# A change to a kernel

A Trainium2 kernel in raw Bass. Each change is traced through the code before it is run; then its result is given, and at the end why.

## The inputs

From the reference program:

~~~python
kernel_name = 'mk_audio_tower_d2_tok_audfeat512_r4_a16ca2'
~~~

The reference program's inputs, by name, type and shape:

~~~text
x: float32 [8, 64, 750]
L0_tok_weight: float32 [128, 64, 9]
L0_tok_bias: float32 [128]
L0_attn_delta_w: float32 [128, 128]
L0_attn_qkv_w: float32 [128, 128]
L0_attn_g1: float32 [16]
L0_attn_g2: float32 [16]
L0_attn_g3: float32 [16]
L0_ffn_Wg: float32 [128, 16]
L0_ffn_bg: float32 [16]
L0_ffn_We: float32 [16, 128, 128]
L0_ffn_be: float32 [16, 128]
L1_attn_Wq: float32 [128, 128]
L1_attn_Wk: float32 [128, 128]
L1_attn_Wv: float32 [128, 128]
L1_attn_Wb: float32 [128, 128]
L1_attn_Wo: float32 [128, 128]
L1_attn_ln_g: float32 [128]
L1_attn_ln_b: float32 [128]
L1_ffn_W_hash: float32 [4, 128]
L1_ffn_W1: float32 [64, 128, 512]
L1_ffn_b1: float32 [64, 512]
L1_ffn_W2: float32 [64, 512, 128]
L1_ffn_b2: float32 [64, 128]
~~~

## The kernel

This version passes the check below. Parts that the changes do not touch are left out, as marked.

~~~python
import numpy as np
import concourse.bass as bass
from concourse import mybir
from contextlib import ExitStack
FP32 = mybir.dt.float32
BF16 = mybir.dt.bfloat16
I32 = mybir.dt.int32
ALU = mybir.AluOpType
ACT = mybir.ActivationFunctionType
AX = mybir.AxisListType
B, CIN, L = 8, 64, 750
D, H, F = 128, 8, 16
TT, NT = 125, 6
NTILES = B * NT
HALF = L // 2
# ... lines 16 to 18 left out
G = 2
# ... lines 20 to 35 left out
    def sbuf(self, name, shape, dt=FP32):
        return self.stack.enter_context(self.nc.sbuf_tensor(f"{self.stage}_{name}", shape, dt))
# ... lines 38 to 40 left out
def convolution(nc, io, h, stats, psum, ident):
    with Memory(nc, "conv") as m:
# ... lines 43 to 52 left out
        with nc.Block() as block:
# ... lines 54 to 68 left out
            def _(pe):
                pe.wait_ge(loaded, 80)
                pe.wait_ge(padded, 4)
                with pe.Fori(0, B // 2) as i:
                    for u in range(2):
                        pe.wait_ge(conv_free, 2 * i + (u + 1))
                        for half in range(2):
                            for j in range(PAIRS):
                                rows = 128 if j < PAIRS - 1 else 64
                                mm = nc.tensor.matmul(
                                    psum[2 * u + half][:, 0:HALF], wconv[0:rows, j, :],
                                    xpad[0:rows, bass.ds(2 * i + u, 1), half * HALF + 2 * j:half * HALF + 2 * j + HALF],
                                    start=(j == 0), stop=(j == PAIRS - 1))
                        mm.then_inc(conv_ready, 1)
                    for u in range(2):
                        pe.wait_ge(hT_ready, 2 * (2 * i + u) + 2)
                        pe.wait_ge(turned_free, 2 * i + (u + 1))
                        for t in range(NT):
                            mm = nc.tensor.transpose(psum[4 + 2 * u + t // 3][0:TT, (t % 3) * D:(t % 3 + 1) * D],
                                                     hT[:, u, t * TT:(t + 1) * TT], ident[:])
                        mm.then_inc(turned_ready, 1)
            @block.scalar
            def _(act):
                act.sem_inc(conv_free, 2)
                with act.Fori(0, B // 2) as i:
                    for u in range(2):
                        act.wait_ge(conv_ready, 2 * i + (u + 1))
                        act.wait_ge(hT_free, 2 * i + (u + 1))
                        for half in range(2):
                            ins = nc.scalar.activation(hT[:, u, half * HALF:(half + 1) * HALF],
                                                       psum[2 * u + half][:, 0:HALF], ACT.Identity, bias=cbias[:])
# ... lines 100 to 123 left out
class Chain:
    def __init__(self, eng, sem, base=0, anchor=None):
        self.eng, self.sem, self.base, self.n, self.anchor = eng, sem, base, 0, anchor
    def add(self, ins):
        ins.then_inc(self.sem, 1)
        self.n += 1
    def settle(self):
        self.eng.wait_ge(self.sem, self.base + self.n)
        if self.anchor is not None:
            self.eng.sem_inc(self.anchor, 1)
    def link(self, ins):
        self.add(ins)
        self.settle()
def spread(scalars, n):
    rows, tiles = scalars.shape
    return scalars.unsqueeze(2).broadcast_to([rows, tiles, n])
# ... lines 140 to 148 left out
    chain.link(nc.vector.scalar_tensor_tensor(out=var, in0=tmp, scalar=0.25, in1=var, op0=ALU.mult, op1=ALU.add))
# ... lines 150 to 173 left out
def head_vectors(nc, io, h, mean, rstd, n3, dmax, pieces_dram, psum, ident, block_ones):
    with Memory(nc, "heads") as m:
# ... lines 176 to 202 left out
        def two_banks(bank):
            return [psum[bank][:, 0:HALF], psum[bank + 1][:, 0:HALF]]
        def split(eng, chain, source, rest, out, first):
            high, middle, low = (out[:, first + k, :] for k in range(PIECES))
# ... lines 207 to 210 left out
        with nc.Block() as block:
# ... lines 212 to 227 left out
            def _(pe):
                pe.wait_ge(setup, 1)
                with pe.Fori(0, B // 2) as i:
                    for u in range(2):
                        pe.wait_ge(xn_ready, 2 * i + (u + 1))
                        pe.wait_ge(dmax_ready, 2 * i + (u + 1))
                        for t in range(NT):
                            mm = nc.tensor.transpose(psum[4 * u + t // 3][:, (t % 3) * TT:(t % 3 + 1) * TT],
                                                     xn[0:TT, u, t, :], ident[0:TT, 0:TT])
                        mm.then_inc(xnT_psum, 1)
                    for u in range(2):
                        pe.wait_ge(xnT_ready, 2 * (2 * i + u) + 2)
                        pe.wait_ge(n3_ready, 2 * i + (u + 1))
                        for half in range(2):
                            mm = nc.tensor.matmul(psum[4 * u + 2 + half][:, 0:HALF], wT[:],
                                                  xnT[:, u, half * HALF:(half + 1) * HALF], start=True, stop=True)
                        mm.then_inc(w_psum, 1)
                    for u in range(2):
                        pe.wait_ge(sq_ready, 2 * (2 * i + u) + 2)
                        for half in range(2):
                            mm = nc.tensor.matmul(psum[4 * u + half][:, 0:HALF], block_ones[:],
                                                  sq[:, u, half * HALF:(half + 1) * HALF], start=True, stop=True)
                        mm.then_inc(ms_psum, 1)
                    for u in range(2):
                        pe.wait_ge(n_ready, 2 * i + (u + 1))
                        for t in range(NT):
                            mm = nc.tensor.transpose(psum[4 * u + 2 + t // 3][0:TT, (t % 3) * D:(t % 3 + 1) * D],
                                                     nT[:, u, t * TT:(t + 1) * TT], ident[:])
                        mm.then_inc(n3_psum, 1)
                        pe.wait_ge(n2_ready, 2 * i + (u + 1))
                        for half in range(2):
                            mm = nc.tensor.matmul(psum[4 * u + half][:, 0:HALF], bound_w[:],
                                                  sq[:, u, half * HALF:(half + 1) * HALF], start=True, stop=True)
                        mm.then_inc(bound_psum, 1)
            @block.scalar
            def _(act):
                act.wait_ge(setup, 1)
                with act.Fori(0, B // 2) as i:
                    for u in range(2):
                        act.wait_ge(xnT_psum, 2 * i + (u + 1))
                        for half in range(2):
                            nc.scalar.activation(xnT[:, u, half * HALF:(half + 1) * HALF],
                                                 psum[4 * u + half][:, 0:HALF], ACT.Identity).then_inc(xnT_ready, 1)
                    for u in range(2):
                        act.wait_ge(w_psum, 2 * i + (u + 1))
                        for half in range(2):
                            nc.scalar.activation(sq[:, u, half * HALF:(half + 1) * HALF],
                                                 psum[4 * u + 2 + half][:, 0:HALF], ACT.Square).then_inc(sq_ready, 1)
                    for u in range(2):
                        act.wait_ge(ms_psum, 2 * i + (u + 1))
                        for half in range(2):
                            nc.scalar.activation(rms[:, u, half * HALF:(half + 1) * HALF],
                                                 psum[4 * u + half][:, 0:HALF], ACT.Sqrt, bias=eps[:]).then_inc(rms_ready, 1)
# ... lines 281 to 292 left out
                        pool.sem_inc(nT_free, 1)
            @block.vector
            def _(dve):
                setup_chain = Chain(dve, dve_chain)
                dve.wait_ge(loaded, 64)
                dve.sem_inc(dmax_ready, 2)
                dve.sem_inc(n3_ready, 2)
                setup_chain.link(nc.vector.memset(eps[:], RMS_EPS))
                setup_chain.link(nc.vector.tensor_tensor(wT[:], wT[:], wTd[:], ALU.add))
                setup_chain.link(nc.vector.tensor_tensor(pcol[:], gcols[:, 0:1], gcols[:, 1:2], ALU.mult))
                setup_chain.link(nc.vector.tensor_scalar(pcol[:], pcol[:], F ** -0.5, None, ALU.mult))
                setup_chain.link(nc.vector.tensor_scalar(pabs[:], pcol[:], -1.0, None, ALU.mult))
                setup_chain.link(nc.vector.tensor_tensor(pabs[:], pabs[:], pcol[:], ALU.max))
                setup_chain.link(nc.vector.tensor_scalar(bound_w[:], block_ones[:], pabs[:], float(F), ALU.mult, ALU.mult))
                dve.sem_inc(setup, 1)
                with dve.Fori(0, B // 2) as i:
                    chain = Chain(dve, dve_chain, setup_chain.n + i * 24)
                    for u in range(2):
                        for t in range(NT):
                            col = (2 * i + u) * NT + t
                            chain.add(nc.vector.tensor_scalar(
                                xn[0:TT, u, t, :], h[0:TT, bass.ds(col, 1), :], mean[0:TT, bass.ds(col, 1)],
                                rstd[0:TT, bass.ds(col, 1)], ALU.subtract, ALU.mult))
                        chain.settle()
                        dve.sem_inc(xn_ready, 1)
                    for u in range(2):
                        dve.wait_ge(rms_ready, 2 * (2 * i + u) + 2)
                        chain.link(nc.vector.reciprocal(rms[:, u, :], rms[:, u, :]))
                        dve.wait_ge(nT_free, 2 * i + (u + 1))
                        for half in range(2):
                            cols = slice(half * HALF, (half + 1) * HALF)
                            ins = nc.vector.tensor_tensor(nT[:, u, cols], psum[4 * u + 2 + half][:, 0:HALF],
                                                          rms[:, u, cols], ALU.mult)
                            chain.add(ins)
                        chain.settle()
                        dve.sem_inc(n_ready, 1)
                        nc.vector.tensor_tensor(sq[:, u, :], nT[:, u, :], nT[:, u, :], ALU.mult).then_inc(n2_ready, 1)
                    for u in range(2):
                        dve.wait_ge(pieces_free, 2 * i + (u + 1))
                        split(nc.vector, chain, nT[:, u, :], rest[:, 0, u, :], pieces[:, u], 0).then_inc(a_split, 1)
                        dve.wait_ge(n3_psum, 2 * i + (u + 1))
                        for k in range(2):
                            ins = nc.vector.tensor_tensor(
                                n3[0:TT, bass.ds((2 * i + u) * NT + 3 * k, 3), :],
                                psum[4 * u + 2 + k][0:TT, 0:3 * D].rearrange("p (t d) -> p t d", d=D),
                                g3row[0:TT, :].unsqueeze(1).broadcast_to([TT, 3, D]), ALU.mult)
                        ins.then_inc(n3_ready, 1)
                        dve.wait_ge(bound_psum, 2 * i + (u + 1))
                        for half in range(2):
                            ins = nc.vector.tensor_reduce(dmax2[:, bass.ds(2 * (2 * i + u) + half, 1)],
                                                          psum[4 * u + half][:, 0:HALF], AX.X, ALU.max)
                        ins.then_inc(dmax_ready, 1)
                        dve.wait_ge(a_split, 2 * i + (u + 1))
                    assert chain.n == 24
                dve.wait_ge(dmax_ready, B + 2)
                nc.vector.tensor_reduce(dmax[:], dmax2[:].rearrange("p (b k) -> p b k", k=2), AX.X, ALU.max).then_inc(setup, 1)
def attention(nc, io, h, stats, n3, dmax, pieces_dram, psum_banks, psum, ident, ones):
    EBUFS = 3
    with Memory(nc, "att") as m:
        piece_a = m.sbuf("piece_a", [KROWS, G, 4, L], BF16)
        piece_b = m.sbuf("piece_b", [KROWS, G, 4, L], BF16)
        w2 = m.sbuf("w2", [128, G, D])
        w2d = m.sbuf("w2d", [128, G, D])
        head_start = m.sbuf("head_start", [128, H])
        dsel = m.sbuf("dsel", [128, B, H])
        guard = m.sbuf("guard", [128, B * H])
        e = m.sbuf("e", [128, EBUFS, 4, L])
        z = m.sbuf("z", [128, EBUFS, 4])
# ... lines 361 to 366 stand in the diff
        guard_psum = m.sem("guard_psum")
        ab_ready = [m.sem(f"ab_ready{g}") for g in range(G)]
        ab_free = [m.sem(f"ab_free{g}") for g in range(G)]
        att_ready, att_free, e_ready, e_free = (m.sem(s) for s in ("att_ready", "att_free", "e_ready", "e_free"))
        values_ready, scales_ready, scaleT_psum, scaleT_free = (
            m.sem(s) for s in ("values_ready", "scales_ready", "scaleT_psum", "scaleT_free"))
        y_psum, y_free, ys_ready, out_psum, out_free = (
            m.sem(s) for s in ("y_psum", "y_free", "ys_ready", "out_psum", "out_free"))
        dve_chain, dve_done = m.sem("dve_chain"), m.sem("dve_done")
# ... lines 376 to 381 stand in the diff
            with eng.Fori(1, B) as b:
                body(b, False)
        with nc.Block() as block:
            @block.sync
            def _(sp):
                sp.dma_start(w2[:], io["w_qkv_rows"]).then_inc(loaded, 16)
                sp.dma_start(w2d[:], io["w_delta_rows"]).then_inc(loaded, 16)
                sp.dma_start(head_start[:], io["head_start"]).then_inc(loaded, 16)
                with sp.Fori(0, B) as b:
                    for g in range(G):
                        sp.wait_ge(ab_free[g], b + 1)
                        for dst, which in ((piece_a, [0, 0, 1, 1, 0, 2]), (piece_b, [3, 4, 3, 4, 5, 3])):
                            for k, piece in enumerate(which):
                                src = pieces_dram[bass.ds(b, 1), piece, g * 64:(g + 1) * 64, :]
                                sp.dma_start(dst[k * F:(k + 1) * F, g, :, :],
                                             src.rearrange("o (q f) t -> f (o q) t", f=F)).then_inc(ab_ready[g], 16)
            @block.tensor
            def _(pe):
                pe.wait_ge(setup, 1)
                nc.tensor.matmul(psum[6][:, 0:B * H], ones[:], dsel[:].rearrange("p b h -> p (b h)"),
                                 start=True, stop=True).then_inc(guard_psum, 1)
                pe.sem_inc(ab_free[0], 1)
                pe.sem_inc(ab_free[1], 1)
                pe.wait_ge(setup, 2)
                def scores(b, s, q):
                    g, j = divmod(s, NT)
                    if j == 0 and q == 0:
                        pe.wait_ge(ab_ready[g], 192 * b + 192)
                    pe.wait_ge(att_free, 4 * SETS * b + (4 * s + q + 1))
                    for half in range(2):
                        mm = nc.tensor.matmul(psum[2 * (q % 2) + half][0:TT, 0:HALF],
                                              piece_a[:, g, q, j * TT:(j + 1) * TT],
                                              piece_b[:, g, q, half * HALF:(half + 1) * HALF], start=True, stop=True)
                    mm.then_inc(att_ready, 1)
                    if j == NT - 1 and q == 3:
                        pe.wait_ge(att_ready, 4 * SETS * b + (4 * s + q + 1))
                        pe.sem_inc(ab_free[g], 1)
                def weigh(b, s, k):
                    j = s % NT
                    half, lo, hi = CUTS[k]
                    if j == 0:
                        if k % 2 == 1:
                            lo = hi
                        else:
# ... lines 426 to 496 stand in the diff
                                e[0:TT, s % EBUFS, q, :].rearrange("p (a t) -> p a t", a=2),
                                psum_banks[0:TT, 2 * (q % 2):2 * (q % 2) + 2, 0:HALF], ACT.Exp,
                                bias=guard[0:TT, bass.ds(H * b + 4 * g + q, 1)],
                                accum_out=z[0:TT, s % EBUFS, q:q + 1]).then_inc(att_free, 1)
            @block.vector
            def _(dve):
                chain = Chain(dve, dve_chain)
                dve.wait_ge(loaded, 48)
                chain.link(nc.vector.memset(scales[:], 1.0))
                chain.link(nc.vector.tensor_tensor(w2[:], w2[:], w2d[:], ALU.add))
                chain.link(nc.vector.tensor_tensor(dsel[:], dmax[:].unsqueeze(2).broadcast_to([128, B, H]),
                                                   head_start[:].unsqueeze(1).broadcast_to([128, B, H]), ALU.mult))
# ... lines 509 to 515 stand in the diff
                    dve.wait_ge(scaleT_psum, G * b + (g + 1))
                    for half in range(2):
                        chain.add(nc.vector.tensor_copy(scaleT[:, half * HALF:(half + 1) * HALF],
# ... lines 519 to 531 stand in the diff
                    dve.wait_ge(out_psum, b + 1)
                    for k in range(2):
                        rows = h[0:TT, bass.ds(b * NT + 3 * k, 3), :]
                        chain.add(nc.vector.tensor_tensor(rows, rows, psum[6 + k][0:TT, 0:3 * D].rearrange(
                            "p (t d) -> p t d", d=D), ALU.add))
                    chain.settle()
                    dve.sem_inc(out_free, 1)
                def statistics(b, chain):
                    for t in range(NT):
                        chain.add(nc.vector.bn_stats(stats[0:TT, bass.ds(b * NT + t, 1), :],
                                                     h[0:TT, bass.ds(b * NT + t, 1), :]))
                    chain.settle()
                def weights(b, s, chain):
# ... lines 545 to 551 stand in the diff
                    z_inv = rz[0:TT, slot, :].unsqueeze(2).broadcast_to([TT, 4, F])
                    chain.link(nc.vector.tensor_tensor(values[0:TT, slot, :, 1, :], v, z_inv, ALU.mult))
                    dve.sem_inc(values_ready, 1)
                    chain.link(nc.vector.tensor_copy(scales[0:TT, g, j, :, 0, :], z_inv))
                    dve.sem_inc(scales_ready, 1)
                counted = []
# ... lines 558 to 575 stand in the diff
                    else:
                        assert chain.n == per_batch
                end_of_batch = 2 + 2 + 2 + NT
                per_batch = 4 * SETS + 4 + end_of_batch
                batches(dve, body)
# ... lines 581 to 587 stand in the diff
    for t in range(NT):
        col = batch * NT + t
        chain.add(nc.vector.tensor_scalar(
            xn[0:TT, t, :], h[0:TT, bass.ds(col, 1), :], mean[0:TT, bass.ds(col, 1)],
            rstd[0:TT, bass.ds(col, 1)], ALU.subtract, ALU.mult))
    chain.settle()
def expert_of_batch(nc, io, h, stats, mean, rstd, psum, ident, ones):
    NE = 16
    with Memory(nc, "expert_of_batch") as m:
        xn = m.sbuf("xn", [128, 2, NT, D])
        xnT = m.sbuf("xnT", [128, B, L])
        sums = m.sbuf("sums", [128, B, 2])
        wg = m.sbuf("wg", [128, NE])
        bg = m.sbuf("bg", [1, NE])
        scores = m.sbuf("scores", [1, B, NE])
        best = m.sbuf("best", [1, B])
        picks = m.sbuf("picks", [1, B, NE])
        countdown = m.sbuf("countdown", [1, NE])
        gate = m.sbuf("gate", [1, B])
        index = m.sbuf("index", [1, B], I32)
        gates = m.sbuf("gates", [128, B])
        w_sel = m.sbuf("w_sel", [128, B, D])
        b_sel = m.sbuf("b_sel", [1, B, D])
        w_gated = m.sbuf("w_gated", [128, 2, D])
        b_gated = m.sbuf("b_gated", [1, 2, D])
        xT = m.sbuf("xT", [128, 2, L])
        loaded, xn_ready, xnT_psum, xnT_ready, scores_psum = (
            m.sem(s) for s in ("loaded", "xn_ready", "xnT_psum", "xnT_ready", "scores_psum"))
        dve_chain, exp_in, exp_out, index_ready, picked, gates_psum = (
            m.sem(s) for s in ("dve_chain", "exp_in", "exp_out", "index_ready", "picked", "gates_psum"))
        gates_ready, gated_ready, xT_ready, xT_free, y_psum, y_free = (
            m.sem(s) for s in ("gates_ready", "gated_ready", "xT_ready", "xT_free", "y_psum", "y_free"))
        with nc.Block() as block:
            @block.sync
            def _(sp):
                sp.dma_start(wg[:], io["moe0_wg"]).then_inc(loaded, 16)
                sp.dma_start(bg[:], io["moe0_bg"]).then_inc(loaded, 16)
                sp.dma_start(countdown[:], io["countdown"]).then_inc(loaded, 16)
                sp.wait_ge(index_ready, 1)
                for b in range(B):
                    e = sp.value_load(index[0:1, b:b + 1], min_val=0, max_val=NE - 1)
                    sp.dma_start(w_sel[:, b, :], io["moe0_we"][bass.ds(e, 1), :, :].rearrange("o p n -> p (o n)")
                                 ).then_inc(picked, 16)
                    sp.dma_start(b_sel[:, b, :], io["moe0_be"][bass.ds(e, 1), :]).then_inc(picked, 16)
            @block.tensor
            def _(pe):
                with pe.Fori(0, B // 2) as i:
                    for u in range(2):
                        pe.wait_ge(xn_ready, 2 * i + (u + 1))
                        pe.wait_ge(xT_free, 2 * i + (u + 1))
                        for t in range(NT):
                            mm = nc.tensor.transpose(psum[2 * u + t // 3][:, (t % 3) * TT:(t % 3 + 1) * TT],
                                                     xn[0:TT, u, t, :], ident[0:TT, 0:TT])
                        mm.then_inc(xnT_psum, 1)
                pe.wait_ge(xnT_ready, 2 * B)
                pe.wait_ge(loaded, 48)
                for b in range(B):
                    for half in range(2):
                        mm = nc.tensor.matmul(psum[4][0:1, b * NE:(b + 1) * NE], sums[:, b, half:half + 1], wg[:],
                                              start=(half == 0), stop=(half == 1))
                mm.then_inc(scores_psum, 1)
                pe.wait_ge(gates_ready, 1)
                nc.tensor.matmul(psum[5][:, 0:B], ones[0:1, :], gate[:], start=True, stop=True).then_inc(gates_psum, 1)
                with pe.Fori(0, B // 2) as i:
                    for u in range(2):
                        pe.wait_ge(gated_ready, 2 * i + (u + 1))
                        pe.wait_ge(xT_ready, 2 * i + (u + 1))
                        pe.wait_ge(y_free, 2 * i + (u + 1))
# ... lines 656 to 660 left out
                        mm.then_inc(y_psum, 1)
            @block.scalar
            def _(act):
                act.sem_inc(xT_free, 2)
                with act.Fori(0, B // 2) as i:
                    for u in range(2):
                        act.wait_ge(xnT_psum, 2 * i + (u + 1))
                        for half in range(2):
                            nc.scalar.activation(
                                xnT[:, bass.ds(2 * i + u, 1), half * HALF:(half + 1) * HALF],
                                psum[2 * u + half][:, 0:HALF], ACT.Identity,
# ... lines 672 to 676 left out
                nc.scalar.activation(picks[:], scores[:], ACT.Exp).then_inc(exp_out, 1)
                with act.Fori(0, B // 2) as i:
                    for u in range(2):
                        act.wait_ge(y_free, 2 * i + (u + 1))
# ... lines 681 to 684 left out
            def _(dve):
# ... lines 686 to 712 left out
                dve.sem_inc(y_free, 2)
                after = NTILES + chain.n
                with dve.Fori(0, B // 2) as i:
                    chain = Chain(dve, dve_chain, after + 2 * (4 + NT) * i)
                    for u in range(2):
# ... lines 718 to 722 left out
                        chain.settle()
                        dve.sem_inc(gated_ready, 1)
                    for u in range(2):
                        dve.wait_ge(y_psum, 2 * i + (u + 1))
# ... lines 727 to 730 left out
                        chain.settle()
                        dve.sem_inc(y_free, 1)
# ... lines 733 to 735 left out
                        chain.settle()
                    assert chain.n == 2 * (4 + NT)
C = 10
SUB = C // 2
# ... lines 740 to 742 left out
def delta_projections(nc, io, h, mean, rstd, kq_all, v_all, beta, k_rows_dram, psum, ident):
    with Memory(nc, "proj") as m:
# ... lines 745 to 756 left out
        with nc.Block() as block:
# ... lines 758 to 771 left out
            def _(pe):
                pe.wait_ge(s["loaded"], 64)
                with pe.Fori(0, B) as b:
                    pe.wait_ge(s["xn_ready"], b + 1)
                    pe.wait_ge(s["kT_taken"], 2 * b + 2)
                    for t in range(NT):
                        mm = nc.tensor.transpose(psum[t // 3][:, (t % 3) * TT:(t % 3 + 1) * TT],
                                                 xn[0:TT, t, :], ident[0:TT, 0:TT])
# ... lines 780 to 792 left out
                    for which in range(2):
                        pe.wait_ge(s["v_taken" if which == 0 else "b_taken"], b + 1)
                        base = 5 if which == 0 else 0
                        for t in range(NT):
                            mm = nc.tensor.transpose(psum[base + t // 3][:, (t % 3) * TT:(t % 3 + 1) * TT],
                                                     kqn[0:TT, t, which * D:(which + 1) * D], ident[0:TT, 0:TT])
                        mm.then_inc(s["kT_psum"], 1)
            @block.scalar
            def _(act):
                act.sem_inc(s["kT_taken"], 2)
                with act.Fori(0, B) as b:
                    act.wait_ge(s["xnT_psum"], b + 1)
                    for half in range(2):
                        nc.scalar.activation(xnT[:, half * HALF:(half + 1) * HALF], psum[half][:, 0:HALF],
# ... lines 807 to 817 left out
                    for which in range(2):
                        act.wait_ge(s["kT_psum"], 2 * b + which + 1)
                        base = 5 if which == 0 else 0
                        for half in range(2):
                            nc.scalar.activation(turned[:, which, half * HALF:(half + 1) * HALF],
                                                 psum[base + half][:, 0:HALF], ACT.Identity).then_inc(s["kT_ready"], 1)
# ... lines 824 to 828 left out
            def _(dve):
                with dve.Fori(0, B) as b:
# ... lines 831 to 843 left out
                    chain.settle()
# ... lines 845 to 853 left out
                    chain.settle()
# ... lines 855 to 860 left out
                    chain.settle()
                    assert chain.n == 15
def triangular_coefficients(nc, kq_all, beta, coef_dram, psum, block_sum):
    with Memory(nc, "coef") as m:
# ... lines 865 to 881 left out
        with nc.Block() as block:
# ... lines 883 to 925 left out
            def _(dve):
                first = Chain(dve, s["dve_chain"])
                first.add(nc.vector.memset(inv[:], 0.0))
                first.add(nc.vector.memset(neg[:], 0.0))
                first.settle()
                for t in range(SUB):
                    first.add(nc.vector.memset(inv[:, :, :, t, t], 1.0))
                first.settle()
                dve.sem_inc(s["dots_free"], RING)
                def batch(b, base):
                    chain = Chain(dve, s["dve_chain"], base)
                    dve.wait_ge(s["cross_free"], b + 1)
                    for n, (d, width, lo, hi) in enumerate(groups):
# ... lines 939 to 952 left out
                        at = t0 * SUB + s0
                        dst = cross[:, lo:hi, at:at + (s1 - s0 - 1) * (SUB + 1) + 1:SUB + 1]
# ... lines 955 to 958 left out
                    chain.settle()
# ... lines 960 to 967 left out
                    chain.settle()
# ... lines 969 to 976 left out
                    for part in range(2):
                        beta_s = beta[:, bass.ds(b, 1), :].rearrange("p o (c t) -> p (o c) t", t=C)[:, :, part * SUB:(part + 1) * SUB]
                        at = 2 * SUB * SUB * part
                        chain.add(nc.vector.tensor_tensor(
                            out[:, :, at:at + SUB * SUB].rearrange("p c (t s) -> p c t s", s=SUB), inv[:, :, part],
                            beta_s.unsqueeze(2).broadcast_to([128, NCH, SUB, SUB]), ALU.mult))
                    chain.settle()
# ... lines 984 to 987 left out
                with dve.Fori(0, B) as b:
                    assert batch(b, first.n + per * b) == per
# ... lines 990 to 992 left out
def delta_rule(nc, io, kq_all, v_all, u_all, o_all, k_rows_dram, coef_dram, psum_banks, psum):
    with Memory(nc, "delta") as m:
# ... lines 995 to 1021 left out
        def own(x):
            return slice(x * BS, (x + 1) * BS)
# ... lines 1024 to 1030 left out
        with nc.Block() as block:
            @block.sync
            def _(sp):
                sp.dma_start(masks[:], io["pair_masks"]).then_inc(loaded, 16)
                def body(c, u, first, turn, half, uses):
# ... lines 1036 to 1046 left out
            def _(pool):
                def body(c, u, first, turn, half, uses):
# ... lines 1049 to 1051 left out
                    if not first:
# ... lines 1053 to 1062 left out
            def _(pe):
# ... lines 1064 to 1074 left out
                def residuals(c, u, x):
# ... lines 1076 to 1079 left out
                    for b in range(x * BS, (x + 1) * BS):
                        for w in range(4):
                            rows = slice(32 * w, 32 * w + 32)
# ... lines 1083 to 1085 left out
                def add_updates(c, u, x, turn):
# ... lines 1087 to 1089 left out
                    for b in range(x * BS, (x + 1) * BS):
                        for w in range(4):
                            rows = slice(32 * w, 32 * w + C)
# ... lines 1093 to 1099 left out
                def body(c, u, first, turn, half, uses):
                    residuals(c, u, 0)
                    if not first:
# ... lines 1103 to 1108 left out
            def _(act):
# ... lines 1110 to 1128 left out
                def body(c, u, first, turn, half, uses):
                    if not first:
# ... lines 1131 to 1136 left out
            def _(dve):
# ... lines 1138 to 1141 left out
                def body(c, u, first, turn, half, uses):
                    chain = Chain(dve, dve_chain, STREAMS * SOLVE * c + 1)
                    for x in range(STREAMS):
# ... lines 1145 to 1154 left out
                        def residual(out, lo, hi):
                            return nc.vector.tensor_tensor(
                                out, v_all[:, bass.ds(c, 1), b, lo:hi].rearrange("p o b t -> p (o b) t"),
                                psum[RING * x + u][:, 2 * C * BS * x:2 * C * BS * (x + 1)].rearrange(
                                    "p (b a) -> p b a", a=2 * C)[:, :, lo:hi], ALU.subtract)
                        chain.add(residual(r_x, 0, SUB))
                        chain.link(residual(terms[:, :, :, SUB], SUB, C))
# ... lines 1162 to 1174 left out
def within_chunks(nc, kq_all, u_all, o_all, psum, block_sum):
    BUFS = C // 2
    with Memory(nc, "within") as m:
# ... lines 1178 to 1189 left out
        with nc.Block() as block:
# ... lines 1191 to 1218 left out
            def _(dve):
                dve.sem_inc(s["dots_free"], BANKS)
                with dve.Fori(0, B) as b:
# ... lines 1222 to 1238 left out
                    chain.settle()
                    assert chain.n == 2 * len(groups)
def delta_output(nc, io, h, stats, mean, rstd, o_all, psum, ident, ones):
    with Memory(nc, "output") as m:
# ... lines 1243 to 1256 left out
        with nc.Block() as block:
# ... lines 1258 to 1262 left out
            def _(pe):
# ... lines 1264 to 1266 left out
                with pe.Fori(0, B // 2) as i:
                    for u in range(2):
                        pe.wait_ge(s["oT_ready"], 2 * i + (u + 1))
                        pe.wait_ge(s["o_free"], 2 * i + (u + 1))
                        for t in range(NT):
                            mm = nc.tensor.transpose(psum[2 * u + t // 3][0:TT, (t % 3) * D:(t % 3 + 1) * D],
                                                     oT[:, u, t * TT:(t + 1) * TT], ident[:])
# ... lines 1274 to 1302 left out
            def _(dve):
# ... lines 1304 to 1315 left out
                with dve.Fori(0, B // 2) as i:
                    chain = Chain(dve, s["dve_chain"], before + 2 * NT * i)
                    for u in range(2):
# ... lines 1319 to 1322 left out
                        chain.settle()
# ... lines 1324 to 1332 left out
                with dve.Fori(0, B // 2) as i:
                    chain = Chain(dve, s["dve_chain"], before + 2 * (1 + 2 * NT) * i)
                    for u in range(2):
# ... lines 1336 to 1344 left out
                        chain.settle()
# ... lines 1346 to 1349 left out
                        chain.settle()
# ... lines 1351 to 1356 left out
FCH = DFF // D
# ... lines 1358 to 1373 left out
def route(nc, io, h, mean, rstd, xn, weight, slot_in, slot_out, psum, ident, ones):
    with Memory(nc, "route") as m:
# ... lines 1376 to 1398 left out
        with nc.Block() as block:
# ... lines 1400 to 1405 left out
            def _(pe):
                pe.wait_ge(s["loaded"], 48)
                for g in range(NTILES // 3):
# ... lines 1409 to 1411 left out
                    for t in range(3):
                        mm = nc.tensor.transpose(psum[g % 2][:, t * TT:(t + 1) * TT], xn[0:TT, 3 * g + t, :],
                                                 ident[0:TT, 0:TT])
# ... lines 1415 to 1430 left out
                for k in range(NTILES // per_bank):
                    out = psum[k][0:TT, :].rearrange("p (t e) -> p t e", e=NEXP)
                    tiles = slice(k * per_bank, (k + 1) * per_bank)
                    nc.tensor.matmul(out, earlier16[0:TT, 0:TT], both[0:TT, tiles, :], start=True, stop=False)
                    pe.wait_ge(s["prior_ready"], 1)
                    mm = nc.tensor.matmul(out, ones16[0:TT, 0:TT], prior[0:TT, tiles, :], start=False, stop=True)
# ... lines 1437 to 1446 left out
            def _(dve):
# ... lines 1448 to 1469 left out
                chain.settle()
# ... lines 1471 to 1478 left out
                for a in range(ACTIVE):
                    for k in range(NTILES // per_bank):
                        tiles = slice(k * per_bank, (k + 1) * per_bank)
                        chain.add(nc.vector.tensor_tensor(
                            product[0:TT, tiles, :], psum[k][0:TT, :].rearrange("p (t e) -> p t e", e=NEXP),
                            hot[0:TT, a, tiles, :], ALU.mult))
                    chain.settle()
# ... lines 1486 to 1492 left out
                chain.settle()
# ... lines 1494 to 1514 left out
def experts(nc, io, slots_dram, y_dram, psum, ident):
    U = 4
    with Memory(nc, "experts") as m:
        w1 = m.sbuf("w1", [128, U, DFF])
        w2 = m.sbuf("w2", [128, U, FCH, D])
# ... lines 1520 to 1528 left out
        names = "turned_psum xT_ready inner_psum inner_ready y_psum y_ready y_free"
# ... lines 1530 to 1534 left out
        with nc.Block() as block:
            @block.sync
            def _(sp):
                sp.dma_start(b1[:], io["moe1_b1"]).then_inc(biases, 16)
                sp.dma_start(b2[:], io["moe1_b2"].partition_broadcast(128)).then_inc(biases, 16)
                def load(e, u):
                    sp.dma_start(x[0:HP, u], rows(slots_dram, e)).then_inc(got[u], 16)
                    sp.dma_start(w1[:, u, :], w1_of(e)).then_inc(got[u], 16)
                    sp.dma_start(w2[:, u], w2_of(e)).then_inc(got[u], 16)
                for u in range(U):
                    load(u, u)
                with sp.Fori(0, ROUNDS - 1) as i:
                    for u in range(U):
                        sp.wait_ge(s["y_psum"], U * i + (u + 1) + 2)
                        load(U * (i + 1) + u, u)
            @block.gpsimd
            def _(pool):
                with pool.Fori(0, ROUNDS) as i:
                    for u in range(U):
# ... lines 1554 to 1556 left out
                        pool.sem_inc(s["y_free"], 1)
            @block.tensor
            def _(pe):
                def first(i, u):
# ... lines 1561 to 1563 left out
                    for k in range(2):
                        mm = nc.tensor.transpose(psum[4 + u % 2][:, k * HP:(k + 1) * HP], x[0:HP, u, k, :],
                                                 ident[0:HP, 0:HP])
# ... lines 1567 to 1572 left out
                def second(i, u):
                    e = U * i + u
                    pe.wait_ge(s["y_ready"], e + 1)
                    for k in range(2):
                        for j in range(FCH):
                            pe.wait_ge(s["inner_ready"], FCH * e + (j + 1) + FCH)
                            mm = nc.tensor.matmul(psum[6 + u % 2][0:HP, k * D:(k + 1) * D],
                                                  inner[:, u % 2, j, k * HP:(k + 1) * HP], w2[:, u, j, :],
                                                  start=(j == 0), stop=(j == FCH - 1))
                    mm.then_inc(s["y_psum"], 1)
                first(0, 0)
                with pe.Fori(0, ROUNDS - 1) as i:
                    for u in range(U):
                        if u < U - 1:
                            first(i, u + 1)
                        else:
                            first(i + 1, 0)
                        second(i, u)
                for u in range(U):
                    if u < U - 1:
                        first(ROUNDS - 1, u + 1)
                    second(ROUNDS - 1, u)
            @block.scalar
            def _(act):
                act.sem_inc(s["inner_ready"], FCH)
                act.wait_ge(biases, 32)
                with act.Fori(0, ROUNDS) as i:
                    for u in range(U):
                        e = U * i + u
                        act.wait_ge(s["y_psum"], e + 1)
# ... lines 1603 to 1608 left out
            def _(dve):
# ... lines 1610 to 1612 left out
                dve.sem_inc(s["y_psum"], 2)
                dve.sem_inc(s["y_free"], U)
# ... lines 1615 to 1619 left out
                def biased(i, u):
                    e = U * i + u
                    dve.wait_ge(s["y_psum"], e + 1 + 2)
                    dve.wait_ge(s["y_free"], e + 1)
# ... lines 1624 to 1639 left out
def combine(nc, h, weight, slot_out, y_dram, out):
    R = 4
    with Memory(nc, "combine") as m:
# ... lines 1643 to 1646 left out
        with nc.Block() as block:
# ... lines 1648 to 1668 left out
            def _(sp):
                for g in range(NTILES // NT):
                    sp.wait_ge(used, NT * (g + 1))
                    tiles = slice(g * NT, (g + 1) * NT)
                    sp.dma_start(out_tiles[:, tiles, :], h[0:TT, tiles, :]).then_inc(stored, 16)
                sp.wait_ge(stored, 16 * (NTILES // NT))
def tower(nc, io, out):
# ... lines 1676 to 1680 left out
    with Memory(nc, "tower") as m:
# ... lines 1682 to 1685 left out
        ident = m.sbuf("ident", [128, 128])
        ones = m.sbuf("ones", [128, 128])
        banks = m.stack.enter_context(nc.psum_tensor("tower_banks", [128, 8, 512], FP32))
        psum = [banks[:, i, :] for i in range(8)]
        load_constants(nc, "constants", [(ident, io["ident"]), (ones, io["ones"])])
        zero_slots(nc, slots_dram)
        convolution(nc, io, h, stats, psum, ident)
        layernorm_scalars(nc, "ln1", stats, mean, rstd)
        with Memory(nc, "attention_values") as a:
# ... lines 1695 to 1698 left out
            head_vectors(nc, io, h, mean, rstd, n3, dmax, pieces_dram, psum, ident, block_ones)
            attention(nc, io, h, stats, n3, dmax, pieces_dram, banks, psum, ident, ones)
        layernorm_scalars(nc, "ln2", stats, mean, rstd)
        expert_of_batch(nc, io, h, stats, mean, rstd, psum, ident, ones)
        layernorm_scalars(nc, "ln3", stats, mean, rstd)
        with Memory(nc, "delta_values") as a:
# ... lines 1705 to 1708 left out
            with Memory(nc, "delta_rates") as r:
                beta = r.sbuf("beta", [128, B, L])
                delta_projections(nc, io, h, mean, rstd, kq_all, v_all, beta, k_rows_dram, psum, ident)
# ... lines 1712 to 1716 left out
            delta_output(nc, io, h, stats, mean, rstd, o_all, psum, ident, ones)
        layernorm_scalars(nc, "ln4", stats, mean, rstd)
        with Memory(nc, "routing") as a:
# ... lines 1720 to 1723 left out
            route(nc, io, h, mean, rstd, xn, weight, slot_in, slot_out, psum, ident, ones)
            dispatch(nc, xn, slot_in, slots_dram)
            experts(nc, io, slots_dram, y_dram, psum, ident)
# ... lines 1727 to 1736 left out
def kernel(**inputs):
# ... lines 1738 to 1741 left out
    def head_rows(w):
        return np.repeat(w.reshape(G, 4, 1, F, D), 2, axis=2).reshape(G, 128, D).transpose(1, 0, 2)
    taps = given["L0_tok_weight"].transpose(1, 2, 0)
    partition = np.arange(128)
    arrays = {
# ... lines 1747 to 1760 left out
        "ident": np.eye(128, dtype=f32), "ones": np.ones((128, 128), f32),
# ... lines 1762 to 1776 left out
~~~

## The check

Each version is built for the chip and then run in the instruction-level simulator with its race detector on. The run must end, and the outputs must be finite and agree with the reference within bounds. A version can fail by a data race, a semaphore race, a deadlock, NaN or inf, wrong values, a read of memory that it has not written, or a refusal by the build. The simulator fills memory that was never written with NaN and refuses most reads of bytes that still belong to an earlier tile.

## Change 1, to the kernel above

~~~diff
--- before.py
+++ after.py
@@ -361,6 +361,7 @@
         rz = m.sbuf("rz", [128, EBUFS, 4])
         values = m.sbuf("values", [128, EBUFS, 4, 2, F])
         scales = m.sbuf("scales", [128, G, NT, 4, 2, F])
+        first_exp = m.sbuf("first_exp", [1, 1])
         scaleT = m.sbuf("scaleT", [128, L])
         ys = m.sbuf("ys", [128, G, L])
         loaded, setup = m.sem("loaded"), m.sem("setup")
@@ -376,6 +377,7 @@
         gate = m.sem("gate")
         SETS = G * NT
         assert SETS % EBUFS == 0
+        LAG = 6
         CUTS = [(0, 0, 188), (0, 188, HALF), (1, 0, 188), (1, 188, HALF)]
         def batches(eng, body):
             body(0, True)
@@ -426,71 +428,72 @@
                             hi = HALF
                     if k == 0:
                         pe.wait_ge(values_ready, SETS * b + (s + 1))
-                        if j == 0:
-                            pe.wait_ge(y_free, G * b + (s // NT + 1))
+                    if k % 2 == 0 and j == 0:
+                        pe.wait_ge(y_free, 2 * G * b + (2 * (s // NT) + half + 1))
                     for q in range(4 if hi > lo else 0):
                         mm = nc.tensor.matmul(psum[4 + half][32 * q:32 * q + 32, lo:hi],
                                               values[0:TT, s % EBUFS, q, :, :].rearrange("p a f -> p (a f)"),
                                               e[0:TT, s % EBUFS, q, half * HALF + lo:half * HALF + hi],
                                               start=(j == 0), stop=(j == NT - 1), skip_group_check=True)
-                    if k == (3 if j > 0 else 2):
+                    if k % 2 == (1 if j > 0 else 0):
                         mm.then_inc(e_free, 1)
-                        if j == NT - 1:
-                            pe.wait_ge(e_free, SETS * b + (s + 1 + EBUFS))
-                            pe.sem_inc(y_psum, 1)
-                def turn_scales(b, g, tiles):
-                    if tiles[0] == 0:
+                    if k % 2 == 1 and j == NT - 1:
+                        pe.wait_ge(e_free, 2 * (SETS * b + s + EBUFS) + half + 1)
+                        pe.sem_inc(y_psum, 1)
+                def turn_scales(b, g, t):
+                    if t == 0:
                         pe.wait_ge(scales_ready, SETS * b + (g + 1) * NT)
                         pe.wait_ge(out_free, (G + 1) * b + (g + 1))
-                    for t in tiles:
-                        mm = nc.tensor.transpose(psum[6 + t // 3][:, (t % 3) * TT:(t % 3 + 1) * TT],
-                                                 scales[0:TT, g, t, :, :, :].rearrange("p q a f -> p (q a f)"),
-                                                 ident[0:TT, 0:TT])
-                    if tiles[-1] == NT - 1:
+                    mm = nc.tensor.transpose(psum[6 + t // 3][:, (t % 3) * TT:(t % 3 + 1) * TT],
+                                             scales[0:TT, g, t, :, :, :].rearrange("p q a f -> p (q a f)"),
+                                             ident[0:TT, 0:TT])
+                    if t == NT - 1:
                         mm.then_inc(scaleT_psum, 1)
-                def project(b, t):
-                    if t == 0:
-                        pe.wait_ge(ys_ready, G * b + G)
+                def project(b, n):
+                    t, g = divmod(n, G)
+                    if n == 0:
+                        pe.wait_ge(ys_ready, 2 * G * b + 2 * G)
                         pe.wait_ge(out_free, (G + 1) * b + (G + 1))
-                    for g in range(G):
-                        mm = nc.tensor.matmul(psum[6 + t // 3][0:TT, (t % 3) * D:(t % 3 + 1) * D],
-                                              ys[:, g, t * TT:(t + 1) * TT], w2[:, g, :],
-                                              start=(g == 0), stop=(g == G - 1))
-                    if t == NT - 1:
+                    mm = nc.tensor.matmul(psum[6 + t // 3][0:TT, (t % 3) * D:(t % 3 + 1) * D],
+                                          ys[:, g, t * TT:(t + 1) * TT], w2[:, g, :],
+                                          start=(g == 0), stop=(g == G - 1))
+                    if n == G * NT - 1:
                         mm.then_inc(out_psum, 1)
                 def body(b, first):
                     for s in range(SETS):
                         for q in range(4):
                             scores(b, s, q)
-                            n = 4 * s + q - 5
+                            n = 4 * s + q - LAG
                             if n >= 0:
                                 weigh(b, n // 4, n % 4)
                             elif not first:
                                 weigh(b - 1, SETS + n // 4, n % 4)
-                            if s % NT == 0 and q > 0:
-                                if s == NT:
-                                    turn_scales(b, 0, [2 * q - 2, 2 * q - 1])
-                                elif not first:
-                                    turn_scales(b - 1, 1, [2 * q - 2, 2 * q - 1])
-                            at = 4 * s + q - 9
+                            at = 4 * s + q - 1
+                            if 4 * NT <= at < 4 * NT + NT:
+                                turn_scales(b, 0, at - 4 * NT)
                             if 0 <= at < NT and not first:
+                                turn_scales(b - 1, 1, at)
+                            at = 4 * s + q - LAG - 4
+                            if 0 <= at < G * NT and not first:
                                 project(b - 1, at)
                 batches(pe, body)
-                for n in range(4 * SETS - 5, 4 * SETS):
+                for n in range(4 * SETS - LAG, 4 * SETS):
                     weigh(B - 1, n // 4, n % 4)
-                turn_scales(B - 1, 1, list(range(NT)))
                 for t in range(NT):
-                    project(B - 1, t)
+                    turn_scales(B - 1, 1, t)
+                for n in range(G * NT):
+                    project(B - 1, n)
             @block.scalar
             def _(act):
                 act.wait_ge(setup, 2)
                 act.sem_inc(att_free, 2)
-                act.sem_inc(e_free, EBUFS)
+                act.sem_inc(e_free, 2 * EBUFS)
                 act.wait_ge(loaded, 48)
+                nc.scalar.activation(first_exp[:], guard[0:1, 0:1], ACT.Exp)
                 with act.Fori(0, B) as b:
                     for s in range(SETS):
                         g = s // NT
-                        act.wait_ge(e_free, SETS * b + (s + 1))
+                        act.wait_ge(e_free, 2 * (SETS * b + s) + 2)
                         for q in range(4):
                             pass_gate(act, att_ready, 4 * SETS * b + (4 * s + q + 1), gate)
                             nc.scalar.activation(
@@ -509,7 +512,7 @@
                 dve.sem_inc(setup, 1)
                 dve.wait_ge(guard_psum, 1)
                 chain.link(nc.vector.tensor_scalar(guard[:], psum[6][:, 0:B * H], -1.0, None, ALU.mult))
-                dve.sem_inc(y_free, 1)
+                dve.sem_inc(y_free, 2)
                 dve.sem_inc(out_free, 1)
                 dve.sem_inc(setup, 1)
                 def turned_scales(b, g, chain):
@@ -519,13 +522,11 @@
                                                         psum[6 + half][:, 0:HALF]))
                     chain.settle()
                     dve.sem_inc(out_free, 1)
-                def scaled(b, g, chain):
-                    dve.wait_ge(y_psum, G * b + (g + 1))
-                    for half in range(2):
-                        cols = slice(half * HALF, (half + 1) * HALF)
-                        chain.add(nc.vector.tensor_tensor(ys[:, g, cols], psum[4 + half][:, 0:HALF],
-                                                          scaleT[:, cols], ALU.mult))
-                    chain.settle()
+                def scaled(b, g, half, chain):
+                    dve.wait_ge(y_psum, 2 * (G * b + g) + half + 1)
+                    cols = slice(half * HALF, (half + 1) * HALF)
+                    chain.link(nc.vector.tensor_tensor(ys[:, g, cols], psum[4 + half][:, 0:HALF],
+                                                       scaleT[:, cols], ALU.mult))
                     dve.sem_inc(y_free, 1)
                     dve.sem_inc(ys_ready, 1)
                 def residual(b, chain):
@@ -545,7 +546,7 @@
                     g, j = divmod(s, NT)
                     dve.wait_ge(att_free, 4 * SETS * b + (4 * s + 4 + 2))
                     v = n3[0:TT, bass.ds(b * NT + j, 1), g * 64:(g + 1) * 64].rearrange("p o (q f) -> p (o q) f", f=F)
-                    dve.wait_ge(e_free, SETS * b + (s + 1))
+                    dve.wait_ge(e_free, 2 * (SETS * b + s) + 2)
                     slot = s % EBUFS
                     chain.add(nc.vector.tensor_copy(values[0:TT, slot, :, 0, :], v))
                     chain.link(nc.vector.reciprocal(rz[0:TT, slot, :], z[0:TT, slot, :]))
@@ -558,18 +559,15 @@
                 def body(b, first):
                     chain = Chain(dve, dve_done) if first else Chain(dve, dve_done, counted[0] + per_batch * (b - 1))
                     for s in range(SETS):
-                        if s == NT:
-                            turned_scales(b, 0, chain)
-                        if s == 0 and not first:
-                            turned_scales(b - 1, 1, chain)
+                        group_end = (b, 0) if s == NT else (b - 1, 1) if s == 0 and not first else None
+                        if group_end:
+                            turned_scales(*group_end, chain)
+                            scaled(*group_end, 0, chain)
                         weights(b, s, chain)
-                        if s == NT:
-                            scaled(b, 0, chain)
-                        if s == 0 and not first:
-                            scaled(b - 1, 1, chain)
-                        if s == 3 and not first:
+                        if group_end:
+                            scaled(*group_end, 1, chain)
+                        if s == 5 and not first:
                             residual(b - 1, chain)
-                        if s == 4 and not first:
                             statistics(b - 1, chain)
                     if first:
                         counted.append(chain.n)
@@ -581,7 +579,8 @@
                 assert counted[0] == per_batch - end_of_batch
                 chain = Chain(dve, dve_done, counted[0] + per_batch * (B - 1))
                 turned_scales(B - 1, 1, chain)
-                scaled(B - 1, 1, chain)
+                scaled(B - 1, 1, 0, chain)
+                scaled(B - 1, 1, 1, chain)
                 residual(B - 1, chain)
                 statistics(B - 1, chain)
 def normalized_tiles(nc, dve, chain, xn, h, mean, rstd, batch):
~~~

### Trace

1. Hunks in order.
   - New tile `first_exp` [1,1] FP32; new constant `LAG = 6` (the weigh lag was 5).
   - `weigh`: `y_free` is waited per half, `e_free` is incremented per half, `y_psum` is incremented per half (banks 4 and 5).
   - `turn_scales`: one transpose per call (banks 6 and 7), `scaleT_psum` at `t == NT - 1`.
   - `project`: one matmul per call, with `ys_ready` counted as 4 per batch.
   - PE `body`: new call positions `at = 4 * s + q - 1` and `4 * s + q - LAG - 4`; tail loops rewritten.
   - ACT: `e_free` seeded with 6, an extra Exp into `first_exp`, wait `2 * (SETS * b + s) + 2`.
   - DVE: `y_free` seeded with 2, `scaled` per half, `e_free` wait rescaled, `scaled` half 0 moved before `weights` and half 1 after it, `residual` and `statistics` moved to s == 5.

2. `first_exp`: is `guard` written before it is read? ACT has passed `act.wait_ge(setup, 2)`. DVE issues the second `dve.sem_inc(setup, 1)` after `chain.link` on `guard`, which settles. ScalarE may read and write SBUF, and nothing else touches the new 4 bytes. The operand is legal and the read is ordered.

3. `e_free` counts. The seed is 6 and each set adds 2. For j > 0 the increments are at k=1 and k=3; for j == 0 they are at k=0 and k=2, where `hi = HALF` covers the whole half and odd k is empty, so `mm` always exists at an increment. ACT for set s waits for 2s+2, and set s-3 completes at 6+2(s-3)+2 = 2s+2, which is the last user of slot s%3. The DVE wait for `values` is the same number. The `y_psum` wait for half 0 is 2(s+3)+1 = 6+2s+1, and for half 1 it is 6+2s+2. Both match the increments.

4. `y_free` counts. For group number γ = 2b+g, PE needs 2γ+1 for half 0 and 2γ+2 for half 1. The seed of 2 serves γ=0. For γ=1, `scaled(0, 0, 0)` brings the count to 3 and `scaled(0, 0, 1)` to 4, as required. The bank is therefore free half by half.

5. Does the per-half order in DVE let PE advance? At s == NT, DVE runs, in this order: `turned_scales(*group_end, chain)`, `scaled(*group_end, 0, chain)`, `weights(b, s, chain)`, `scaled(*group_end, 1, chain)`. The first begins with `dve.wait_ge(scaleT_psum, G * b + (g + 1))`. For b=0, g=0 that is 1. Its producer has to be placed in the PE stream.

6. PE positions in batch 0, with p = 4s+q. Each p runs `scores(b, s, q)`, then weigh number n = p-6, then `turn_scales` if 24 <= p-1 < 30.
   - p=25: scores, weigh n=19, turn t=0. It waits for `scales_ready` >= 6, met after `weights(0, 5)`, and for `out_free` >= 1, met by the seed.
   - p=26: weigh n=20, turn t=1.
   - p=27: weigh n=21 (set 5, k=1, `y_psum` becomes 1), turn t=2.
   - p=28: weigh n=22, turn t=3.
   - p=29: weigh n=23 (set 5, k=3, `y_psum` becomes 2), turn t=4.
   - p=30 (s=7, q=2): weigh n=24, then turn t=5.

   Only t=5 reaches `if t == NT - 1: mm.then_inc(scaleT_psum, 1)`.

7. Can weigh n=24 pass? It is `weigh(0, 6, 0)`: s=6, j=0, k=0. It executes `pe.wait_ge(values_ready, SETS * b + (s + 1))`, which asks for 7. The increments of `values_ready` come from `dve.sem_inc(values_ready, 1)` in `weights`, one per set. After sets 0 to 5 the count is 6. The seventh comes from `weights(0, 6)`, which DVE reaches only after `turned_scales(0, 0)`.

8. The cycle is closed. DVE waits for `scaleT_psum` >= 1, which needs the turn of t=5. PE stands in front of that turn, in program order, at the wait for `values_ready` >= 7. That needs `weights(0, 6)`, which stands behind the DVE wait. Could another increment break it? The whole `weigh`, `turn_scales`, ACT and DVE streams that use these two semaphores are printed, and neither has a seed. A left-out `pass_gate` takes `att_ready` and `gate` as arguments, neither of them in this cycle.

9. Would reordering on PE save it? The Trainium skill's TensorE page allows only LDWEIGHTS to be pulled ahead of in-flight matmuls; matmuls stay in program order. The blocked wait is itself an instruction of the PE stream, so the transpose for t=5 cannot pass it.

10. Comparison with the removed code: turns ran two per call at s == NT for q = 1, 2, 3, so t=5 was issued at p=27. With a lag of 5, weigh n=24 stood at p=29. The turn therefore preceded the wait by two positions. In the new version both fall on p=30, and the weigh comes first.

11. Does PE get as far as p=30? `scores` at p=30 waits for `att_free` >= 31, which is the seed of 2 plus activations 0 to 28. Activation 28 is in set 7 and needs `e_free` >= 16, which is set 4 complete: weigh n=19, issued at p=25. Sets up to 5 have their values. PE therefore arrives and stops there.

12. Other places, briefly. The same pattern arises at the batch boundary: `turn_scales(b - 1, 1, 5)` falls at p=6, after `weigh(b, 0, 0)` with n=0, against `turned_scales(b - 1, 1)` ahead of `weights(b, 0)`. `project` ends at p = 10+11 = 21, and DVE's `residual` at s=5 follows `weights` of set 5. In the tail all turns follow all weighs, but DVE has issued every `weights` of the last batch before it waits in `turned_scales(B - 1, 1)`, so no further loop appears there.

13. Weighing: the counts of `e_free`, `y_free` and `y_psum` are consistent, and no unordered access was found ahead of this point. The wait cycle at batch 0, p=30 depends on no schedule, so the forecast is a deadlock between PE and DVE in the first batch.

Verdict before the run: it deadlocks (chance of passing: 3 in 100).

### Result

The version deadlocked.

~~~text
DeadlockException: Deadlock detected!
simulate(): machine quiescent with 7 timeline(s) still parked — deadlock:
  Core 0: PE waits for DVE, DVE waits for PE.
  The program has branches, so an instruction said to be still to come may never run.
  Core 0: PE is stuck at I-1525 (EventSemaphore, just before kernel.py:434): att_values_ready (Sem111) is 6 and must be >= 7. DVE I-2744 (EventSemaphore, just before kernel.py:556) would add 1, but comes 10 instructions after I-2728, where DVE is stuck; 17 more instructions would add to it.
  Core 0: DVE is stuck at I-2728 (TensorCopy, kernel.py:521): att_scaleT_psum (Sem113) is 0 and must be >= 1. PE I-1530 (Matmult, kernel.py:447) would add 1, but comes 5 instructions after I-1525, where PE is stuck; 3 more instructions would add to it.
  Core 0: PL is stuck at I-3409 (EventSemaphore, just before kernel.py:34): barrier_Pool_Activation_PE_DVE_SP_gather (Sem96) is 0 and must be >= 4. SP I-3406 (Drain) would add 1, but comes 21 instructions after I-11121, where SP is stuck; 119 more instructions would add to it.
  Core 0: ACT is stuck at I-2533 (EventSemaphore, just before kernel.py:499): att_att_ready (Sem107) is 31 and must be >= 32. PE I-1533 (Matmult, kernel.py:414) would add 1, but comes 7 instructions after I-1525, where PE is stuck; 64 more instructions would add to it.
  ... the rest is left out
~~~

## Trying a fix

Steps 6 to 8 found this: PE stands at `values_ready` 6 of 7 (I-1525), DVE at `scaleT_psum` 0 of 1 (I-2728), each ahead of the increment the other needs. The turn of t=5 must precede `weigh(b, 6, 0)`, and at the batch boundary `weigh(b, 0, 0)`; swapping them within a position does both and keeps `LAG`.

~~~diff
--- before.py
+++ after.py
@@ -464,4 +464,9 @@
                         for q in range(4):
                             scores(b, s, q)
+                            at = 4 * s + q - 1
+                            if 4 * NT <= at < 4 * NT + NT:
+                                turn_scales(b, 0, at - 4 * NT)
+                            if 0 <= at < NT and not first:
+                                turn_scales(b - 1, 1, at)
                             n = 4 * s + q - LAG
                             if n >= 0:
@@ -469,9 +474,4 @@
                             elif not first:
                                 weigh(b - 1, SETS + n // 4, n % 4)
-                            at = 4 * s + q - 1
-                            if 4 * NT <= at < 4 * NT + NT:
-                                turn_scales(b, 0, at - 4 * NT)
-                            if 0 <= at < NT and not first:
-                                turn_scales(b - 1, 1, at)
                             at = 4 * s + q - LAG - 4
                             if 0 <= at < G * NT and not first:
~~~

At p=30 and at the boundary's p=6 the sixth transpose now precedes the wait that needs the next `weights`. The moved waits are the new risk: at p=25 the turn needs `weights` of set 5 and the previous `residual`, whose scores and projections are already issued. Weigh n=19 now follows that turn, but set 5 needs only set 2 released. No count changes. A fault hidden in later batches remains possible, though the counts agree. Chance of passing: 88 in 100.

The patched version passed the check.

The run confirms that putting the turn ahead of the weigh within one position cures the cycle in all eight batches, the boundary included; no chip ran the patched version. `LAG`, the per-half counts and the call positions stay. In exchange, weighs 19 and 43 of a batch's sequence no longer precede the first turn's waits. Another place to mend is the offset (not run): `at = 4 * s + q` would put t=5 at position 29, and at position 5 at the boundary.

## Why change 1 failed

The deciding rule comes from the code and is confirmed by the message: a producer must not stand behind a wait whose increment its consumer issues only after it has waited for that producer.

Before the change the order was safe by distance: the last two tiles turned at position 27 and weigh 24 came at position 29. The change moved both onto one position, where the order of the calls inside the loop body decides.

A chip would hang too (not run): the Trainium skill's page on hangs names an unsatisfiable set of semaphore waits as a usual cause.

The trace in hindsight. Steps 6 to 8 decided it, and step 11 also holds, since ACT is stuck with `att_att_ready` at 31, so the scores of position 30 were issued. Step 8 set `pass_gate` aside by its arguments, its body being left out; the two stuck waits in the message bear that out. The second place, step 12's batch boundary, was never reached in the failing run. The patched version still has t=5 at position 6 there, but ahead of weigh 0, and its run went through every boundary.

To carry over. When a change re-times calls in a software-pipelined stream, tabulate position by position where the last producer call and the first wait for something that its consumer does only after that producer now fall, including their order within one position.
